# A change to a kernel

A Trainium2 kernel in raw Bass. Each change is traced through the code before it is run; then its result is given, and at the end why.

## The inputs

From the reference program:

~~~python
kernel_name = 'mk_seq_preln_d1_jaxref_r4_5a07e1'
~~~

The reference program's inputs, by name, type and shape:

~~~text
L0_attn_x: float32 [8, 1024, 256]
L0_attn_W_q: float32 [256, 256]
L0_attn_W_k: float32 [256, 256]
L0_attn_W_v: float32 [256, 256]
L0_attn_W_o: float32 [256, 256]
L0_attn_log_c: float32 []
L0_attn_beta: float32 []
L0_attn_attention_bias: float32 []
L0_ffn_kernel: bfloat16 [256, 256]
L0_ffn_input_scale: float32 [1]
L0_ffn_kernel_scale: float32 [1]
L0_ffn_bias: bfloat16 [256]
~~~

## The kernel

This version passes the check below. Parts that the changes do not touch are left out, as marked.

~~~python
import math
from contextlib import ExitStack
import concourse.bass as bass
from concourse import mybir
ALU = mybir.AluOpType
ACT = mybir.ActivationFunctionType
AX = mybir.AxisListType
F32 = mybir.dt.float32
BF16 = mybir.dt.bfloat16
I32 = mybir.dt.int32
P = 128
ACT_SET = "natural_log_exp_and_others"
EPS = 1e-5
U_EXACT = 1100.0
A_FLOOR = 1e-8
THETA_MAX = 14.4
EXPONENT_MAX = 60.0
B, S, D = 8, 1024, 256
H, DH = 16, 16
HG, HPG = 4, 4
GT = 4
GTOK = GT * P
NG = B * S // GTOK
NJ = B * HG
KT = S // P
QH = S // GTOK
VW = DH + 3
OW = DH + 2
RU = 19
Q_PARTS = (0, 0, 0, 1, 1, 2)
K_PARTS = (0, 1, 2, 0, 1, 0)
RS = RU * len(Q_PARTS)
QPJ = QH * KT
SLOTS = HG * QPJ
# ... lines 35 to 41 stand in the diff
class Steps:
    def __init__(self, eng, sem, start):
        self.eng, self.sem, self.start, self.n = eng, sem, start, 0
    def __call__(self, ins):
        ins.then_inc(self.sem, 1)
        self.n += 1
        self.eng.wait_ge(self.sem, self.start + self.n)
    def mark(self, ins):
        ins.then_inc(self.sem, 1)
        self.n += 1
    def settle(self):
        self.eng.wait_ge(self.sem, self.start + self.n)
def quantise_e4m3fn(v, steps, values, spare, spare2, out):
    steps(v.tensor_scalar(spare.bitcast(I32), values.bitcast(I32), 0x7F800000, None, ALU.bitwise_and))
    steps(v.tensor_scalar(spare, spare, 2.0 ** -6, 1.5 * 2.0 ** 20, ALU.max, ALU.mult))
    steps(v.tensor_tensor(spare2, values, spare, ALU.add))
    steps(v.tensor_tensor(out, spare2, spare, ALU.subtract))
def hold(eng, passed):
    eng.sem_inc(passed, 1)
def _sb(nc, ctx, name, shape, dt=F32):
    return ctx.enter_context(nc.sbuf_tensor(name, shape, dt))
def _sem(nc, ctx, name):
    return ctx.enter_context(nc.semaphore(name))
def emit_setup(nc, g):
    with ExitStack() as ctx:
        def sb(name, shape, dt=F32):
            return _sb(nc, ctx, name, shape, dt)
        wraw = sb("wraw", [P, 4, 2, D])
        kraw = sb("kraw", [P, 2, D], BF16)
        kval, ktmp, ktmp2 = sb("kval", [P, 2 * D]), sb("ktmp", [P, 2 * D]), sb("ktmp2", [P, 2 * D])
        srow = sb("srow", [1, 8])
        brow = sb("brow", [1, D], BF16)
# ... lines 74 to 80 left out
        with nc.Block() as block:
# ... lines 82 to 123 left out
            def _(act):
# ... lines 125 to 137 left out
                for k in range(4):
                    act.wait_ge(wt_ps, k + 1)
                    dst = g.wT[:, :, k * D:(k + 1) * D] if k < 3 else g.woT[:, :, :]
                    act.activation(dst, g.ps[:, 2 + k, :].rearrange("p (c o) -> p c o", c=2),
# ... lines 142 to 167 left out
                step(v.tensor_scalar(g.ZS, t[:, 26:27], g.ISQC, 0.5, ALU.mult, ALU.mult))
                step(v.reciprocal(g.INV_SIN, t[:, 3:4]))
                step(v.reciprocal(g.INV_SK, t[:, 4:5]))
                step(v.tensor_scalar(g.S_OUT, t[:, 3:4], t[:, 4:5], None, ALU.mult))
                v.wait_ge(k_in, 16)
                step(v.tensor_scalar(kval[:, :], kraw[:, :, :].rearrange("p c d -> p (c d)"), g.INV_SK, None,
                                     ALU.mult))
                quantise_e4m3fn(v, step, kval[:, :], ktmp[:, :], ktmp2[:, :], kval[:, :])
                step(v.tensor_scalar(ktmp[:, :], kval[:, :], 3.4028234e38 / 460.0, 0.0, ALU.mult, ALU.mult))
                step(v.tensor_tensor(g.kq[:, :, :].rearrange("p c d -> p (c d)"), kval[:, :], ktmp[:, :], ALU.add))
                step(v.memset(g.run_max[:, :], 0.0))
def project_stage(nc, ctx, g, b7_filled, b7_copied, opens, open_rdy):
    def sb(name, shape, dt=F32):
        return _sb(nc, ctx, name, shape, dt)
    PER = 29
    xt, xn = sb("xt", [P, GT, D]), sb("xn", [P, GT, D])
    stats, mv = sb("stats", [P, GT, 6]), sb("mv", [P, GT, 2])
    veps, lnv, rstd, rtmp = (sb(n, [P, GT]) for n in ("veps", "lnv", "rstd", "rtmp"))
    xnT = sb("xnT", [P, 2, GTOK])
    qkv = sb("qkv", [P, GT, 3 * H, DH])
    ss, lnss, y, y2 = (sb(n, [P, GT, 3 * H]) for n in ("ss", "lnss", "y", "y2"))
    nrm, e, rp, tn, tt, f, a = (sb(n, [P, GT, 2 * H]) for n in ("nrm", "e", "rp", "tn", "tt", "f", "a"))
    vg = sb("vg", [P, GT, H])
    qk_rows = sb("qk_rows", [P, 2, GT, H, RU])
    v_rows = sb("v_rows", [P, HG, GT, HPG, VW])
    parts = sb("parts", [P, 3, HG, GTOK], BF16)
    rest = sb("rest", [P, HG, GTOK])
    amax = sb("amax", [P, 3, 2 * H])
    amax_r, prod = sb("amax_r", [2 * H, 1]), sb("prod", [1, 3 * H])
    (x_in, var_rdy, rs0_rdy, xn_rdy, red_done, sq_rdy, ss_rdy, y0_rdy, n_rdy, vg_rdy, e_rdy, small_rdy,
     vrow_rdy, rows_rdy, hi_rdy, mid_rdy, low_rdy, T_out, v_out, d_steps, a_steps, amax_rdy, amax_steps) = (
        _sem(nc, ctx, "pr_" + n) for n in (
# ... lines 200 to 217 stand in the diff
            return 18 + k - 33
        return None
    def start_vector(v):
        v.sem_inc(xn_rdy, 1)
        v.sem_inc(v_out, 64)
        v.sem_inc(T_out, 48)
        v.sem_inc(red_done, 2)
        v.sem_inc(rows_rdy, 1)
        v.sem_inc(low_rdy, 1)
        v.sem_inc(vrow_rdy, 1)
        v.sem_inc(b7_copied, 1)
        v.memset(qk_rows[:, :, :, :, :], 0.0).then_inc(d_steps, 1)
        v.wait_ge(d_steps, 1)
        v.memset(qk_rows[:, 0, :, :, 16:17], 1.0).then_inc(d_steps, 1)
        v.memset(qk_rows[:, 1, :, :, 17:18], -1.0).then_inc(d_steps, 1)
        for hg in range(HG):
            v.tensor_scalar(v_rows[:, hg, :, :, DH:DH + 1], qk_rows[:, 0, :, 0:HPG, 17:18], g.EAB, None,
                            ALU.add).then_inc(d_steps, 1)
            v.tensor_copy(v_rows[:, hg, :, :, DH + 1:DH + 2], qk_rows[:, 0, :, 0:HPG, 17:18]).then_inc(d_steps, 1)
        v.wait_ge(d_steps, 3 + 2 * HG)
    def sync(sp, b, u, k):
        n = 2 * b + u
        if k == 0:
            sp.wait_ge(xn_rdy, n + 1)
            hold(sp, passed_sp)
            sp.dma_start(xt[:, :, :], g.x_g[bass.ds(n, 1)].rearrange("a p t d -> (a p) t d")).then_inc(x_in, 16)
        if k == 25:
            sp.wait_ge(vrow_rdy, 2 * n + 3)
            hold(sp, passed_sp)
            for hg in range(HG):
# ... lines 248 to 254 stand in the diff
                for part in range(3):
                    sp.dma_start(dst[bass.ds(4 * b, HG), part, :, u * GTOK:(u + 1) * GTOK].rearrange(
# ... lines 257 to 270 stand in the diff
                ins = pool.tensor_tensor(
# ... lines 272 to 283 stand in the diff
                    hold(pool, passed_pool)
                    pool.tensor_copy(parts[0:TR, 1, m % 4, :], rest[0:TR, m % 4, :]).then_inc(mid_rdy, 1)
                    pool.wait_ge(mid_rdy, 8 * n + m + 1)
                    pool.tensor_tensor(parts[0:TR, 2, m % 4, :], rest[0:TR, m % 4, :], parts[0:TR, 1, m % 4, :],
                                       ALU.subtract).then_inc(low_rdy, 1)
    def tensor(pe, b, u, k, second):
        idx = uses_at(u, k, second)
        if idx is None:
            return
        n = 2 * b + u
        bank = g.ps[:, 7, :]
        if idx == 0:
            pe.wait_ge(xn_rdy, n + 2)
        if idx == 2:
            pe.wait_ge(b7_copied, use(b, u, 1) + 2)
        if idx in (10, 14):
            pe.wait_ge(rows_rdy, 2 * n + (idx - 10) // 4 + 2)
            pe.wait_ge(small_rdy, n + 1)
        if idx == 18:
            pe.wait_ge(amax_rdy, 2 * b + 1)
        if idx == 19:
            pe.wait_ge(amax_rdy, 2 * b + 2)
        pe.wait_ge(b7_copied, use(b, u, idx) + 1)
        if idx < 2:
            for t in range(GT):
                ins = pe.transpose(bank[:, t * P:(t + 1) * P], xn[:, t, idx * P:(idx + 1) * P], g.ident[:, :])
        elif idx < 10:
            t, half = (idx - 2) // 2, idx % 2
            for dc in range(2):
                ins = pe.matmul(bank[:, 0:384], xnT[:, dc, t * P:(t + 1) * P],
                                g.wT[:, dc, half * 384:(half + 1) * 384], start=dc == 0, stop=dc == 1)
        elif idx < 18:
            qk, m = (idx - 10) // 4, (idx - 10) % 4
            for t in range(GT):
                ins = pe.transpose(bank[0:TR, t * P:(t + 1) * P],
                                   qk_rows[:, qk, t, m * HPG:(m + 1) * HPG, :].rearrange("p h r -> p (h r)"),
# ... lines 320 to 326 left out
    def copy(v, b, u, k, second):
        idx = uses_at(u, k, second)
        if idx is None:
# ... lines 330 to 332 left out
        v.wait_ge(b7_filled, use(b, u, idx) + 1)
        if idx < 2:
            v.tensor_copy(xnT[:, idx, :], bank).then_inc(b7_copied, 1)
        elif idx < 10:
            t, half = (idx - 2) // 2, idx % 2
            if idx == 2:
                v.wait_ge(rows_rdy, 2 * n + 1)
                v.wait_ge(vrow_rdy, 2 * n + 1)
            v.tensor_copy(qkv[:, t, 24 * half:24 * (half + 1), :].rearrange("p h d -> p (h d)"),
                          bank[:, 0:384]).then_inc(b7_copied, 1)
        elif idx < 18:
            m = idx - 10
            if m % 4 == 0:
                v.wait_ge(T_out, 48 * (2 * n + m // 4 + 1))
            v.tensor_copy(parts[0:TR, 0, m % 4, :], bank[0:TR, :]).then_inc(hi_rdy, 1)
            v.wait_ge(hi_rdy, 8 * n + m + 1)
            v.tensor_tensor(rest[0:TR, m % 4, :], bank[0:TR, :], parts[0:TR, 0, m % 4, :],
                            ALU.subtract).then_inc(b7_copied, 1)
        elif idx == 18:
            v.tensor_reduce(amax_r[:, :], bank[0:2 * H, 0:P], AX.X, ALU.max).then_inc(amax_steps, 1)
            v.wait_ge(amax_steps, 4 * b + 1)
            v.sem_inc(b7_copied, 1)
            v.sem_inc(amax_rdy, 1)
        else:
            v.tensor_copy(prod[:, 0:2 * H], bank[0:1, 0:2 * H]).then_inc(amax_steps, 1)
            v.wait_ge(amax_steps, 4 * b + 2)
            v.sem_inc(b7_copied, 1)
            v.tensor_tensor(prod[:, 2 * H:], prod[:, 0:H], prod[:, H:2 * H], ALU.mult).then_inc(amax_steps, 1)
            v.wait_ge(amax_steps, 4 * b + 3)
            v.tensor_reduce(prod[:, 0:HG], prod[:, 2 * H:].rearrange("p (g h) -> p g h", g=HG), AX.X,
                            ALU.max).then_inc(amax_steps, 1)
            v.wait_ge(amax_steps, 4 * b + 4)
# ... lines 365 to 387 stand in the diff
            step.settle()
            hold(v, passed_v)
            for t in range(GT):
# ... lines 391 to 397 stand in the diff
            step(v.tensor_tensor(rtmp[:, :], rtmp[:, :], veps[:, :], ALU.mult))
            step(v.tensor_scalar(rtmp[:, :], rtmp[:, :], -0.5, 1.5, ALU.mult, ALU.add))
            step(v.tensor_tensor(rstd[:, :], rstd[:, :], rtmp[:, :], ALU.mult))
            for t in range(GT):
# ... lines 402 to 409 stand in the diff
            if t == GT - 1:
# ... lines 411 to 417 stand in the diff
            step(v.tensor_tensor(y2[:, :, :], y2[:, :, :], ss[:, :, :], ALU.mult))
            step(v.tensor_scalar(y2[:, :, :], y2[:, :, :], -0.5, 1.5, ALU.mult, ALU.add))
            step(v.tensor_tensor(y[:, :, :], y[:, :, :], y2[:, :, :], ALU.mult))
# ... lines 421 to 427 stand in the diff
            step.mark(v.tensor_scalar(tn[:, :, :], e[:, :, :], -1.0, 1.0, ALU.mult, ALU.add))
            step(v.tensor_tensor(a[:, :, :], e[:, :, :], rp[:, :, :], ALU.mult))
            step.mark(v.tensor_tensor(tn[:, :, :], tn[:, :, :], rp[:, :, :], ALU.mult))
            step(v.tensor_tensor(a[:, :, :], a[:, :, :], rp[:, :, :], ALU.mult))
            step.mark(v.tensor_tensor(tt[:, :, :], tn[:, :, :], tn[:, :, :], ALU.mult))
            step.mark(v.tensor_tensor(f[:, :, 0:H], tn[:, :, 0:H], yqk[:, :, 0:H], ALU.mult))
            step.mark(v.scalar_tensor_tensor(f[:, :, H:], tn[:, :, H:], 2.0, yqk[:, :, H:], ALU.mult, ALU.mult))
            step(v.tensor_scalar(a[:, :, :], a[:, :, :], 4.0, A_FLOOR, ALU.mult, ALU.max))
            step(v.reciprocal(rp[:, :, :], a[:, :, :]))
            rq, rk = qk_rows[:, 0], qk_rows[:, 1]
            v.tensor_copy(rq[:, :, :, 17], tt[:, :, 0:H])
            v.tensor_copy(rq[:, :, :, 18], rp[:, :, 0:H])
            v.tensor_scalar(rk[:, :, :, 16], tt[:, :, H:], -1.0, None, ALU.mult).then_inc(small_rdy, 1)
            v.wait_ge(v_out, 64 * (n + 1))
            for hg in range(HG):
                ins = v.tensor_copy(v_rows[:, hg, :, :, DH + 2], rp[:, :, H + hg * HPG:H + (hg + 1) * HPG])
            ins.then_inc(vrow_rdy, 1)
# ... lines 445 to 451 stand in the diff
    p.stored = ((T_out, 96 * NG + 48), (v_out, 64 * NG + 64))
    p.T_out, p.v_out = T_out, v_out
    return p
def finish_stage(nc, ctx, g, prefix, b6_filled, b6_copied):
    def sb(name, shape, dt=F32):
        return _sb(nc, ctx, prefix + name, shape, dt)
    PER = 23
    o_in = sb("o_in", [P, HG, GT, HPG, OW])
    xt = sb("xt", [P, GT, D])
    rs = sb("rs", [P, HG, GT, HPG])
    on, sq = sb("on", [P, GT, H, DH]), sb("osq", [P, GT, H, DH])
    ss, lnss, y, y2 = (sb("o" + n, [P, GT, H]) for n in ("ss", "lnss", "y", "y2"))
    ocT = sb("ocT", [P, 2, GTOK])
    x1 = sb("x1", [P, GT, D])
    stats, mv = sb("stats", [P, GT, 6]), sb("mv", [P, GT, 2])
    veps, lnv, rstd, rtmp, rmax = (sb(n, [P, GT]) for n in ("veps", "lnv", "rstd", "rtmp", "rmax"))
    xb, xq = sb("xb", [P, GT, D], BF16), sb("xq", [P, GT, D], BF16)
    vf, sp1, sp2 = xt[:, :, :], on[:, :, :, :].rearrange("p t h d -> p t (h d)"), \
        sq[:, :, :, :].rearrange("p t h d -> p t (h d)")
    xqT = sb("xqT", [P, 2, GTOK], BF16)
    yb, yb2 = sb("yb", [P, GT, D], BF16), sb("yb2", [P, GT, D], BF16)
    res = sb("res", [P, GT, D])
    (f_in, rs_rdy, on_rdy, osq_rdy, oss_rdy, oy_rdy, oy2_rdy, oc_rdy, var_rdy, rs0_rdy, xb_rdy, vf_rdy, sp_rdy,
     sum_rdy, xq_rdy, yb2_rdy, res_rdy, res_out, steps_v, steps_a) = (
        _sem(nc, ctx, prefix + n) for n in (
            "in", "rs", "on", "osq", "oss", "oy", "oy2", "oc", "var", "rs0", "xb", "vf", "sp", "sum", "xq", "yb2",
# ... lines 478 to 486 stand in the diff
    def sync(sp, n, b, u, k, sums_stored):
        if k == 0:
            sp.wait_ge(res_rdy, n + 1)
            if sums_stored is not None:
                sp.wait_ge(sums_stored[u], 16 * (4 * b + 4))
            hold(sp, passed_sp)
            sp.dma_start(xt[:, :, :], g.x_g[bass.ds(n, 1)].rearrange("a p t d -> (a p) t d")).then_inc(f_in, 16)
            for hg in range(HG):
# ... lines 495 to 501 stand in the diff
    def gpsimd(pool, n, k):
        if k == 5:
            pool.wait_ge(rs_rdy, n + 1)
            for hg in range(HG):
                ins = pool.tensor_tensor(on[:, :, hg * HPG:(hg + 1) * HPG, :], o_in[:, hg, :, :, 0:DH],
                                         rs[:, hg].unsqueeze(3).broadcast_to([P, GT, HPG, DH]), ALU.mult)
            ins.then_inc(on_rdy, 1)
            pool.wait_ge(on_rdy, n + 1)
            pool.tensor_tensor(sq[:, :, :, :], on[:, :, :, :], on[:, :, :, :], ALU.mult).then_inc(osq_rdy, 1)
        if k == 11:
            pool.wait_ge(oy2_rdy, n + 1)
            pool.tensor_tensor(on[:, :, :, :].rearrange("p t h d -> p (t h) d"),
                               on[:, :, :, :].rearrange("p t h d -> p (t h) d"),
# ... lines 515 to 526 stand in the diff
    def tensor(pe, n, k, second, use):
        idx = uses_at(k, second)
        if idx is None:
            return
        bank = g.ps[:, 6, :]
        if idx == 0:
            pe.wait_ge(oc_rdy, n + 1)
        if idx == 2:
            pe.wait_ge(b6_copied, use(1) + 2)
        if idx == 4:
            pe.wait_ge(xq_rdy, n + 1)
        if idx == 5:
            pe.wait_ge(b6_copied, use(4) + 2)
        pe.wait_ge(b6_copied, use(idx) + 1)
        if idx < 2:
            for t in range(GT):
                ins = pe.transpose(bank[:, t * P:(t + 1) * P],
                                   on[:, t, idx * 8:(idx + 1) * 8, :].rearrange("p h d -> p (h d)"), g.ident[:, :])
        elif idx in (2, 3):
            for a in range(2):
                t = 2 * (idx - 2) + a
                for dc in range(2):
                    ins = pe.matmul(bank[:, a * D:(a + 1) * D], ocT[:, dc, t * P:(t + 1) * P],
                                    g.woT[:, dc, :], start=dc == 0, stop=dc == 1)
        elif idx == 4:
            for dc in range(2):
                for t in range(GT):
                    ins = pe.transpose(psb[:, dc * GTOK + t * P:dc * GTOK + (t + 1) * P],
                                       xq[:, t, dc * P:(dc + 1) * P], g.ident_b[:, :])
        else:
            for a in range(2):
                t = 2 * (idx - 5) + a
                for dc in range(2):
                    ins = pe.matmul(bank[:, a * D:(a + 1) * D], xqT[:, dc, t * P:(t + 1) * P],
                                    g.kq[:, dc, :], start=dc == 0, stop=dc == 1)
        ins.then_inc(b6_filled, 1)
    def copy(v, n, k, second, use):
        idx = uses_at(k, second)
        if idx is None:
            return
        bank = g.ps[:, 6, :]
        v.wait_ge(b6_filled, use(idx) + 1)
        if idx < 2:
            v.tensor_copy(ocT[:, idx, :], bank).then_inc(b6_copied, 1)
        elif idx in (2, 3):
            two = slice(2 * (idx - 2), 2 * (idx - 2) + 2)
            v.tensor_tensor(x1[:, two, :].rearrange("p t d -> p (t d)"),
                            xt[:, two, :].rearrange("p t d -> p (t d)"), bank, ALU.add).then_inc(b6_copied, 1)
            v.wait_ge(b6_copied, use(idx) + 2)
        elif idx == 4:
            v.tensor_copy(xqT[:, :, :], psb.rearrange("p (c n) -> p c n", c=2)).then_inc(b6_copied, 1)
        else:
            two = slice(2 * (idx - 5), 2 * (idx - 5) + 2)
            v.tensor_scalar(yb[:, two, :].rearrange("p t d -> p (t d)"), bank, g.S_OUT, None,
                            ALU.mult).then_inc(b6_copied, 1)
            v.wait_ge(b6_copied, use(idx) + 2)
            v.sem_inc(yb2_rdy, 1)
    def scalar(act, n, k):
        if k == 8:
            act.wait_ge(oss_rdy, n + 1)
# ... lines 587 to 593 stand in the diff
            act.activation(rstd[:, :], lnv[:, :], ACT.Exp, scale=-0.5).then_inc(rs0_rdy, 1)
    def vector(v, n, k):
        step = Steps(v, steps_v, PER * n + steps_before.get(k, 0))
        if k == 5:
            v.wait_ge(f_in, 80 * (n + 1))
            step(v.reciprocal(rs[:, :, :, :], o_in[:, :, :, :, DH]))
            v.sem_inc(rs_rdy, 1)
        if k == 8:
            v.wait_ge(osq_rdy, n + 1)
            step(v.tensor_reduce(ss[:, :, :], sq[:, :, :, :], AX.X, ALU.add))
            v.tensor_scalar(ss[:, :, :], ss[:, :, :], EPS * EPS, None, ALU.max).then_inc(oss_rdy, 1)
        if k == 11:
            v.wait_ge(oss_rdy, n + 1)
            v.wait_ge(oy_rdy, n + 1)
            step(v.tensor_tensor(y2[:, :, :], y[:, :, :], y[:, :, :], ALU.mult))
            step(v.tensor_tensor(y2[:, :, :], y2[:, :, :], ss[:, :, :], ALU.mult))
# ... lines 610 to 616 stand in the diff
            hold(v, passed_v)
            for t in range(GT):
# ... lines 619 to 625 stand in the diff
            step(v.tensor_tensor(rtmp[:, :], rtmp[:, :], veps[:, :], ALU.mult))
            step(v.tensor_scalar(rtmp[:, :], rtmp[:, :], -0.5, 1.5, ALU.mult, ALU.add))
            step(v.tensor_tensor(rstd[:, :], rstd[:, :], rtmp[:, :], ALU.mult))
            for t in range(GT):
                ins = v.tensor_scalar(xb[:, t, :], x1[:, t, :], mv[:, t, 0:1], rstd[:, t:t + 1],
                                      ALU.subtract, ALU.mult)
            step(ins)
            step(v.tensor_scalar(vf, xb[:, :, :], g.INV_SIN, None, ALU.mult))
# ... lines 634 to 650 stand in the diff
    return p
def emit_layer(nc, g):
    with ExitStack() as ctx:
        def sb(name, shape, dt=F32):
            return _sb(nc, ctx, name, shape, dt)
        qS = sb("qS", [P, 2, HPG, S], BF16)
        kS = sb("kS", [P, 2, HPG, S], BF16)
        vt = sb("vt", [P, 2, KT, HPG, VW])
        opens = sb("opens", [1, HG], I32)
        rqb = sb("rqb", [P, HPG, GTOK])
        U = sb("U", [P, RING, HPG, GTOK])
        OTs = sb("OTs", [P, 2, GTOK])
        Os = sb("Os", [P, 2, GT, HPG, OW])
        low = sb("low", [P, 2, HPG, GTOK], BF16)
        count = sb("count", [P, OW], BF16)
        past = sb("past", [P, 1])
        cm = sb("cm", [P, SLOTS // KT])
        red, ones_c = sb("red", [P, 2]), sb("ones_c", [P, 1])
        names = ("d_rdy", "clamped", "past_rdy", "low_rdy", "counted", "ln_done", "exp_done", "pv_done", "bc_rdy", "rqb_rdy", "m_rdy",
                 "ot_free", "max_steps", "zeroed", "opens", "b6_filled", "b6_copied", "b7_filled", "b7_copied")
        (d_rdy, clamped, past_rdy, low_rdy, counted, ln_done, exp_done, pv_done, bc_rdy, rqb_rdy, m_rdy, ot_free,
         max_steps, zeroed, open_rdy, b6_filled, b6_copied, b7_filled, b7_copied) = (
            _sem(nc, ctx, "at_" + n) for n in names)
        passed_v, passed_sp, passed_pe, passed_act = (
            _sem(nc, ctx, "at_passed_" + n) for n in ("v", "sp", "pe", "act"))
        in_rdy = [_sem(nc, ctx, f"at_in{u}") for u in range(2)]
        o_out = [_sem(nc, ctx, f"at_o_out{h}") for h in range(2)]
        IN_UNIT = 16 * (2 * len(Q_PARTS) + 1)
# ... lines 679 to 685 stand in the diff
        MISSING6 = len(order6) - len(first6)
        def use6(i, key, first):
            return first6[key] if first else len(order6) * i - MISSING6 + place6[key]
        def finish_use(i, u):
            return lambda idx: use6(i, ("finish", u, idx), False)
        def last_use(u):
            return lambda idx: use6(B, ("sums", 0), False) + 1 + 7 * u + idx
        def split(q):
            return (q // QPJ) % HG, (q % QPJ) // KT, q % KT
        def run(body, eng):
            body(0, first=True)
            with eng.Fori(1, B - 1) as i:
# ... lines 698 to 706 stand in the diff
                def load(i, u4):
                    j, u = HG * i + u4, u4 % 2
                    for buf, d, order in ((qS, g.qT_d, Q_PARTS), (kS, g.kT_d, K_PARTS)):
                        rows = d.rearrange("j c (h r) s -> j c r h s", h=HPG)
                        for n, part in enumerate(order):
                            sp.dma_start(buf[n * RU:(n + 1) * RU, u], rows[bass.ds(j, 1), part].rearrange(
                                "a r h s -> (a r) h s")).then_inc(in_rdy[u], 16)
                    sp.dma_start(vt[:, u].rearrange("p k h w -> p k (h w)"),
                                 g.v_d[bass.ds(j, 1)].rearrange("a (k p) f -> p (a k) f", p=P)).then_inc(in_rdy[u], 16)
                def load_next(i, u4):
                    j = HG * i + u4
                    sp.wait_ge(pv_done, QPJ * j + RING)
                    hold(sp, passed_sp)
                    sp.wait_ge(ln_done, QPJ * j + 1)
                    hold(sp, passed_sp)
                    if u4 == HG - 1:
                        wait_operands(i + 2)
                        load(i + 1, 0)
                    else:
                        load(i, u4 + 1)
                def wait_operands(batches):
                    sp.wait_ge(project.T_out, 192 * batches + 48)
                    hold(sp, passed_sp)
                    sp.wait_ge(project.v_out, 128 * batches + 64)
                    hold(sp, passed_sp)
                def store(i, x, first=False):
                    qh = (x + 1) % 2
                    j = HG * i + (x + 1) // 2 - 1
                    sp.wait_ge(b6_copied, use6(i, ("sums", x), first) + 2)
                    hold(sp, passed_sp)
                    sp.dma_start(g.o_d[bass.ds(j, 1), qh * GTOK:(qh + 1) * GTOK, :].rearrange(
                        "a (t p) f -> p (a t) f", p=P), Os[:, qh].rearrange("p t h w -> p t (h w)")).then_inc(o_out[qh], 16)
                def body(i, first=False, last=False):
                    for s in range(SLOTS):
# ... lines 741 to 744 left out
                        if not first:
                            for u, k in finish_slots(s):
                                finish.sync(sp, 2 * i - 2 + u, i - 1, u, k, o_out)
# ... lines 748 to 752 left out
                for u in range(2):
                    for k in range(PROJECT_SLOTS):
# ... lines 755 to 759 left out
                for u in range(2):
                    for k in range(FINISH_SLOTS):
                        finish.sync(sp, 2 * B - 2 + u, B - 1, u, k, o_out)
# ... lines 763 to 766 left out
                sp.wait_ge(finish.stored, 16 * NG + 16)
            @block.gpsimd
            def _(pool):
                def body(i, first=False, last=False):
                    for s in range(SLOTS):
                        if not first:
                            for u, k in finish_slots(s):
                                finish.pool(pool, 2 * i - 2 + u, k)
# ... lines 775 to 777 left out
                for u in range(2):
                    for k in range(PROJECT_SLOTS):
                        project.pool(pool, 0, u, k)
                run(body, pool)
                for u in range(2):
                    for k in range(FINISH_SLOTS):
                        finish.pool(pool, 2 * B - 2 + u, k)
            @block.tensor
            def _(pe):
# ... lines 787 to 816 left out
                def to_token_rows(i, x, first=False):
                    pe.wait_ge(ot_free, (SLOTS // KT) * i + x + 2)
                    pe.wait_ge(b6_copied, use6(i, ("sums", x), first) + 1)
# ... lines 820 to 830 left out
                def uses_before(i, s, first):
                    before = [key for at, _, key in order6 if at < s and (not first or key in first6)]
# ... lines 833 to 865 left out
                def later_uses(i, s, second, first, last):
                    if s % KT == 5 and not second and (s > KT or not first):
                        to_token_rows(i, s // KT, first)
                    if not first:
                        for u, k in finish_slots(s):
                            finish.tensor(pe, 2 * i - 2 + u, k, second, finish_use(i, u))
                    if not last:
                        for u, k in project_slots(s):
                            project.tensor(pe, i + 1, u, k, second)
                for u in range(2):
                    for k in range(PROJECT_SLOTS):
                        for second in range(2):
                            project.tensor(pe, 0, u, k, second)
                run(body, pe)
                to_token_rows(B, 0)
                for u in range(2):
                    for k in range(FINISH_SLOTS):
                        for second in range(2):
                            finish.tensor(pe, 2 * B - 2 + u, k, second, last_use(u))
# ... lines 885 to 887 left out
            def _(act):
# ... lines 889 to 904 left out
                def unit(i, u4, is_open, first, last):
                    for s in range(QPJ * u4, QPJ * (u4 + 1)):
# ... lines 907 to 909 left out
                        if not first:
                            for u, k in finish_slots(s):
                                finish.scalar(act, 2 * i - 2 + u, k)
# ... lines 913 to 927 left out
                for u in range(2):
                    for k in range(PROJECT_SLOTS):
                        project.scalar(act, 0, u, k)
                run(body, act)
                for u in range(2):
                    for k in range(FINISH_SLOTS):
                        finish.scalar(act, 2 * B - 2 + u, k)
            @block.vector
            def _(v):
# ... lines 937 to 950 left out
                finish.start_vector(v)
# ... lines 952 to 984 left out
                def copy_rows(i, x, first=False):
                    v.wait_ge(b6_filled, use6(i, ("sums", x), first) + 1)
# ... lines 987 to 991 left out
                    v.wait_ge(b6_copied, use6(i, ("sums", x), first) + 2)
                    v.tensor_reduce(cm[:, x:x + 1], Os[:, qh, :, :, OW - 1], AX.XY, ALU.max)
                def copies(i, s, second, first, last):
                    if s % KT == 5 and not second and (s > KT or not first):
                        copy_rows(i, s // KT, first)
                    if not first:
                        for u, k in finish_slots(s):
                            finish.copy(v, 2 * i - 2 + u, k, second, finish_use(i, u))
                    if not last:
                        for u, k in project_slots(s):
                            project.copy(v, i + 1, u, k, second)
                def unit(i, u4, is_open, first, last):
                    for s in range(QPJ * u4, QPJ * (u4 + 1)):
# ... lines 1005 to 1015 left out
                        if not first:
                            for u, k in finish_slots(s):
                                finish.vector(v, 2 * i - 2 + u, k)
# ... lines 1019 to 1039 left out
                for u in range(2):
                    for k in range(PROJECT_SLOTS):
                        for second in range(2):
                            project.copy(v, 0, u, k, second)
# ... lines 1044 to 1051 left out
                for u in range(2):
                    for k in range(FINISH_SLOTS):
                        for second in range(2):
                            finish.copy(v, 2 * B - 2 + u, k, second, last_use(u))
                        finish.vector(v, 2 * B - 2 + u, k)
# ... lines 1057 to 1064 left out
def emit_general(nc, g):
    with ExitStack() as ctx:
# ... lines 1067 to 1079 left out
        def steps(eng, body, stored=None):
            needed = eng.value_load(g.flag[0:1, 0:1], min_val=0, max_val=2 * P)
            with eng.If(needed > 0):
# ... lines 1083 to 1086 left out
                if stored is not None:
                    eng.wait_ge(stored, 16 * (NJ * HPG * KT + 1))
        with nc.Block() as block:
            @block.sync
            def _(sp):
                def body(j, h, t, n):
                    sp.wait_ge(gout, 16 * (n + 1))
                    hold(sp, passed_sp)
                    for c, part in enumerate(Q_PARTS):
                        sp.dma_start(Qs[c * RU:(c + 1) * RU, :], g.qT_d[bass.ds(j, 1), part, bass.ds(h * RU, RU),
                                                                     bass.ds(t * P, P)].rearrange(
                            "a r s -> (a r) s")).then_inc(gin, 16)
                    for c, part in enumerate(K_PARTS):
                        sp.dma_start(Ks[c * RU:(c + 1) * RU, :], g.kT_d[bass.ds(j, 1), part, bass.ds(h * RU, RU),
# ... lines 1101 to 1179 left out
def emit_finish_again(nc, g):
    with ExitStack() as ctx:
        b6_filled, b6_copied = (_sem(nc, ctx, "rf_" + n) for n in ("filled", "copied"))
        finish = finish_stage(nc, ctx, g, "rf_", b6_filled, b6_copied)
        def groups(eng, group):
            needed = eng.value_load(g.flag[0:1, 0:1], min_val=0, max_val=2 * P)
            with eng.If(needed > 0):
                with eng.Fori(0, B) as i:
                    for u in range(2):
                        for k in range(FINISH_SLOTS):
                            group(i, u, k, lambda idx: 14 * i + 7 * u + idx)
                if eng is nc.sync:
                    eng.wait_ge(finish.stored, 16 * NG + 16)
        with nc.Block() as block:
            @block.sync
            def _(sp):
                groups(sp, lambda i, u, k, use: finish.sync(sp, 2 * i + u, i, u, k, None))
            @block.gpsimd
            def _(pool):
                groups(pool, lambda i, u, k, use: finish.pool(pool, 2 * i + u, k))
            @block.tensor
            def _(pe):
                def group(i, u, k, use):
                    for second in range(2):
                        finish.tensor(pe, 2 * i + u, k, second, use)
                groups(pe, group)
            @block.scalar
            def _(act):
                act.preload_act_table_set(ACT_SET)
                groups(act, lambda i, u, k, use: finish.scalar(act, 2 * i + u, k))
            @block.vector
            def _(v):
                v.sem_inc(b6_copied, 1)
                finish.start_vector(v)
                def group(i, u, k, use):
                    for second in range(2):
                        finish.copy(v, 2 * i + u, k, second, use)
                    finish.vector(v, 2 * i + u, k)
                groups(v, group)
def layer_kernel(nc, x, W_q, W_k, W_v, W_o, log_c, beta, attention_bias, ffn_w, input_scale, kernel_scale,
                 ffn_bias, out):
    assert tuple(x.shape) == (B, S, D) and (QH, GT) == (2, 4)
# ... lines 1222 to 1226 left out
    g.qT_d = nc.dram_tensor("qT_scratch", [NJ, 3, TR, S], BF16, kind="Internal").ap()
    g.kT_d = nc.dram_tensor("kT_scratch", [NJ, 3, TR, S], BF16, kind="Internal").ap()
# ... lines 1229 to 1269 left out
~~~

## The check

Each version is built for the chip and then run in the instruction-level simulator with its race detector on. The run must end, and the outputs must be finite and agree with the reference within bounds. A version can fail by a data race, a semaphore race, a deadlock, NaN or inf, wrong values, a read of memory that it has not written, or a refusal by the build. The simulator fills memory that was never written with NaN and refuses most reads of bytes that still belong to an earlier tile.

## Change 1, to the kernel above

~~~diff
--- before.py
+++ after.py
@@ -35,7 +35,8 @@
 TR = HPG * RU
 RING = 4
 GROUP_USES = 18
-PROJECT_SLOTS, FINISH_SLOTS = 35, 31
+PROJECT_SLOTS, FINISH_SLOTS = 35, 32
+PROJECT_AT, FINISH_AT = (0, 25), (4, 32)
 FLT_MAX = 3.4028234e38
 class Shared:
     pass
@@ -200,18 +201,18 @@
             "x_in", "var", "rs0", "xn", "red_done", "sq", "ss", "y0", "n", "vg", "e", "small",
             "vrow", "rows", "hi", "mid", "low", "T_out", "v_out", "v_steps", "a_steps", "amax", "amax_steps"))
     passed_v, passed_sp, passed_pool, passed_pe = (_sem(nc, ctx, "pr_passed_" + n) for n in ("v", "sp", "pool", "pe"))
-    steps_before = {4: 0, 7: 8, 19: 12, 22: 17}
+    steps_before = {3: 0, 6: 8, 20: 12, 23: 17}
     def squares(t):
         return rest[:, 2 * (t % 2):2 * (t % 2) + 2, :].rearrange("p a n -> p (a n)")[:, 0:3 * D]
     def use(b, u, idx):
         return (2 * GROUP_USES + 2) * b + GROUP_USES * u + idx
     def uses_at(u, k, second):
-        if k == 8:
+        if k == 7:
             return second
-        if 10 <= k < 14:
-            return 2 + 2 * (k - 10) + second
-        if k in (24, 25):
-            return 10 + 2 * (k - 24) + second
+        if 8 <= k < 16 and not second:
+            return 2 + k - 8
+        if k in (25, 26):
+            return 10 + 2 * (k - 25) + second
         if k in (30, 31):
             return 14 + 2 * (k - 30) + second
         if u == 1 and k in (33, 34) and not second:
@@ -248,7 +249,7 @@
                 sp.dma_start(g.v_d[bass.ds(4 * b + hg, 1), u * GTOK:(u + 1) * GTOK, :].rearrange(
                     "b (t p) f -> p (b t) f", p=P),
                     v_rows[:, hg].rearrange("p t h w -> p t (h w)")).then_inc(v_out, 16)
-        for at, qk, dst in ((28, 0, g.qT_d), (34, 1, g.kT_d)):
+        for at, qk, dst in ((29, 0, g.qT_d), (34, 1, g.kT_d)):
             if k == at:
                 sp.wait_ge(low_rdy, 8 * n + 4 * qk + 5)
                 hold(sp, passed_sp)
@@ -257,14 +258,14 @@
                         "g p t -> p g t"), parts[0:TR, part]).then_inc(T_out, 16)
     def gpsimd(pool, b, u, k):
         n = 2 * b + u
-        if 11 <= k < 15:
-            t = k - 11
+        if k in (9, 11, 13, 15):
+            t = (k - 9) // 2
             pool.wait_ge(b7_copied, use(b, u, 3 + 2 * t) + 2)
             pool.wait_ge(red_done, 4 * n + t + 1)
             pool.wait_ge(low_rdy, 8 * n + 1)
             src = qkv[:, t].rearrange("p h d -> p (h d)")
             pool.tensor_tensor(squares(t), src, src, ALU.mult).then_inc(sq_rdy, 1)
-        if k == 20:
+        if k == 21:
             pool.wait_ge(vg_rdy, n + 1)
             pool.wait_ge(v_out, 64 * (n + 1))
             for hg in range(HG):
@@ -272,12 +273,12 @@
                     v_rows[:, hg, :, :, 0:DH], qkv[:, :, 2 * H + hg * HPG:2 * H + (hg + 1) * HPG, :],
                     vg[:, :, hg * HPG:(hg + 1) * HPG].unsqueeze(3).broadcast_to([P, GT, HPG, DH]), ALU.mult)
             ins.then_inc(vrow_rdy, 1)
-        if k == 23:
+        if k == 24:
             pool.wait_ge(small_rdy, n + 1)
             for qk, src in ((0, f[:, :, 0:H]), (1, f[:, :, H:])):
                 pool.tensor_tensor(qk_rows[:, qk, :, :, 0:DH], qkv[:, :, qk * H:(qk + 1) * H, :],
                                    src.unsqueeze(3).broadcast_to([P, GT, H, DH]), ALU.mult).then_inc(rows_rdy, 1)
-        for at, qk in ((26, 0), (32, 1)):
+        for at, qk in ((27, 0), (32, 1)):
             if k in (at, at + 1):
                 for m in (4 * qk + 2 * (k - at), 4 * qk + 2 * (k - at) + 1):
                     pool.wait_ge(b7_copied, use(b, u, 10 + m) + 2)
@@ -365,23 +366,23 @@
             v.tensor_scalar(opens[:, :], prod[:, 0:HG], EPS, None, ALU.is_gt).then_inc(open_rdy, 1)
     def scalar(act, b, u, k):
         n = 2 * b + u
-        if k == 4:
+        if k == 3:
             act.wait_ge(var_rdy, n + 1)
             act.activation(lnv[:, :], veps[:, :], ACT.Ln).then_inc(a_steps, 1)
             act.wait_ge(a_steps, 2 * n + 1)
             act.activation(rstd[:, :], lnv[:, :], ACT.Exp, scale=-0.5).then_inc(rs0_rdy, 1)
-        if k == 16:
+        if k == 17:
             act.wait_ge(ss_rdy, n + 1)
             act.activation(lnss[:, :, :], ss[:, :, :], ACT.Ln).then_inc(a_steps, 1)
             act.wait_ge(a_steps, 2 * n + 2)
             act.activation(y[:, :, :], lnss[:, :, :], ACT.Exp, scale=-0.5).then_inc(y0_rdy, 1)
-        if k == 19:
+        if k == 20:
             act.wait_ge(n_rdy, n + 1)
             act.activation(e[:, :, :], nrm[:, :, :], ACT.Exp, scale=g.M2SC).then_inc(e_rdy, 1)
     def vector(v, b, u, k):
         n = 2 * b + u
         step = Steps(v, d_steps, 3 + 2 * HG + PER * n + steps_before.get(k, 0))
-        if k == 4:
+        if k == 3:
             v.wait_ge(x_in, 16 * (n + 1))
             for t in range(GT):
                 step.mark(v.bn_stats(stats[:, t, :], xt[:, t, :]))
@@ -391,7 +392,7 @@
                 step.mark(v.bn_aggr(mv[:, t, :], stats[:, t, :]))
             step.settle()
             v.tensor_scalar(veps[:, :], mv[:, :, 1], EPS, None, ALU.add).then_inc(var_rdy, 1)
-        if k == 7:
+        if k == 6:
             v.wait_ge(rs0_rdy, n + 1)
             v.wait_ge(var_rdy, n + 1)
             step(v.tensor_tensor(rtmp[:, :], rstd[:, :], rstd[:, :], ALU.mult))
@@ -402,8 +403,8 @@
                 ins = v.tensor_scalar(xn[:, t, :], xt[:, t, :], mv[:, t, 0:1], rstd[:, t:t + 1],
                                       ALU.subtract, ALU.mult)
             ins.then_inc(xn_rdy, 1)
-        if 13 <= k < 17:
-            t = k - 13
+        if k in (11, 13, 15, 17):
+            t = (k - 11) // 2
             v.wait_ge(sq_rdy, 4 * n + t + 1)
             v.tensor_reduce(ss[:, t, :], squares(t).rearrange("p (h d) -> p h d", d=DH), AX.X,
                             ALU.add).then_inc(red_done, 1)
@@ -411,7 +412,7 @@
                 v.wait_ge(red_done, 4 * n + 6)
                 v.tensor_scalar(ss[:, :, :], ss[:, :, :], EPS * EPS, None, ALU.max).then_inc(ss_rdy, 1)
         yqk, ssqk = y[:, :, 0:2 * H], ss[:, :, 0:2 * H]
-        if k == 19:
+        if k == 20:
             v.wait_ge(y0_rdy, n + 1)
             v.wait_ge(ss_rdy, n + 1)
             step(v.tensor_tensor(y2[:, :, :], y[:, :, :], y[:, :, :], ALU.mult))
@@ -421,7 +422,7 @@
             v.tensor_tensor(nrm[:, :, :], ssqk, yqk, ALU.mult).then_inc(n_rdy, 1)
             step(v.tensor_scalar(vg[:, :, :], y[:, :, 2 * H:], g.ZS, 1.0, ALU.mult, ALU.min))
             v.tensor_scalar(vg[:, :, :], vg[:, :, :], g.EAB, None, ALU.mult).then_inc(vg_rdy, 1)
-        if k == 22:
+        if k == 23:
             v.wait_ge(e_rdy, n + 1)
             step(v.tensor_scalar(rp[:, :, :], e[:, :, :], 1.0, None, ALU.add))
             step(v.reciprocal(rp[:, :, :], rp[:, :, :]))
@@ -445,7 +446,7 @@
             step(v.tensor_reduce(amax[:, u, :], a[:, :, :].rearrange("p t h -> p h t"), AX.X, ALU.max))
             if u == 1:
                 v.tensor_tensor(amax[:, 2, :], amax[:, 0, :], amax[:, 1, :], ALU.max).then_inc(amax_rdy, 1)
-        assert step.n == {4: 8, 7: 4, 19: 5, 22: 12}.get(k, 0), (k, step.n)
+        assert step.n == {3: 8, 6: 4, 20: 5, 23: 12}.get(k, 0), (k, step.n)
     p = Shared()
     p.start_vector, p.sync, p.pool, p.tensor, p.copy, p.scalar, p.vector = (
         start_vector, sync, gpsimd, tensor, copy, scalar, vector)
@@ -478,9 +479,9 @@
             "res", "out", "steps_v", "steps_a"))
     passed_v, passed_sp = (_sem(nc, ctx, prefix + "passed_" + n) for n in ("v", "sp"))
     psb = g.ps[:, 6, :].bitcast(BF16)
-    steps_before = {5: 0, 8: 1, 11: 2, 16: 6, 19: 14, 22: 21}
+    steps_before = {5: 0, 8: 1, 11: 2, 17: 6, 20: 14, 23: 21}
     def uses_at(k, second):
-        return {(12, 0): 0, (12, 1): 1, (14, 0): 2, (14, 1): 3, (24, 0): 4, (25, 0): 5, (25, 1): 6}.get((k, second))
+        return {(12, 0): 0, (12, 1): 1, (14, 0): 2, (15, 0): 3, (25, 0): 4, (26, 0): 5, (26, 1): 6}.get((k, second))
     def start_vector(v):
         v.sem_inc(res_rdy, 1)
         v.sem_inc(res_out, 16)
@@ -495,7 +496,7 @@
                 sp.dma_start(o_in[:, hg].rearrange("p t h w -> p t (h w)"),
                              g.o_d[bass.ds(4 * b + hg, 1), u * GTOK:(u + 1) * GTOK, :].rearrange(
                                  "a (t p) f -> p (a t) f", p=P)).then_inc(f_in, 16)
-        if k == 30:
+        if k == 31:
             sp.wait_ge(res_rdy, n + 2)
             hold(sp, passed_sp)
             sp.dma_start(g.out_g[bass.ds(n, 1)].rearrange("a p t d -> (a p) t d"), res[:, :, :]).then_inc(res_out, 16)
@@ -515,12 +516,12 @@
                                y[:, :, :].rearrange("p t h -> p (t h)").unsqueeze(2).broadcast_to([P, GT * H, DH]),
                                ALU.mult).then_inc(oc_rdy, 1)
         flat = [a.rearrange("p t d -> p (t d)") for a in (vf, sp1, sp2, xq[:, :, :])]
-        if k == 22:
+        if k == 23:
             pool.wait_ge(sp_rdy, n + 1)
             pool.tensor_tensor(flat[2], flat[0], flat[1], ALU.add).then_inc(sum_rdy, 1)
             pool.wait_ge(sum_rdy, n + 1)
             pool.tensor_tensor(flat[3], flat[2], flat[1], ALU.subtract).then_inc(xq_rdy, 1)
-        if k == 27:
+        if k == 28:
             pool.wait_ge(yb2_rdy, 3 * n + 2)
             pool.tensor_tensor(yb2[:, :, :], yb[:, :, :], g.bias_b[:, :].unsqueeze(1).broadcast_to([P, GT, D]),
                                ALU.add).then_inc(yb2_rdy, 1)
@@ -587,7 +588,7 @@
             act.activation(lnss[:, :, :], ss[:, :, :], ACT.Ln).then_inc(steps_a, 1)
             act.wait_ge(steps_a, 2 * n + 1)
             act.activation(y[:, :, :], lnss[:, :, :], ACT.Exp, scale=-0.5).then_inc(oy_rdy, 1)
-        if k == 16:
+        if k == 17:
             act.wait_ge(var_rdy, n + 1)
             act.activation(lnv[:, :], veps[:, :], ACT.Ln).then_inc(steps_a, 1)
             act.wait_ge(steps_a, 2 * n + 2)
@@ -610,7 +611,7 @@
             step(v.tensor_scalar(y2[:, :, :], y2[:, :, :], -0.5, 1.5, ALU.mult, ALU.add))
             step(v.tensor_tensor(y[:, :, :], y[:, :, :], y2[:, :, :], ALU.mult))
             v.tensor_scalar(y[:, :, :], y[:, :, :], g.ZS, 1.0, ALU.mult, ALU.min).then_inc(oy2_rdy, 1)
-        if k == 16:
+        if k == 17:
             for t in range(GT):
                 step.mark(v.bn_stats(stats[:, t, :], x1[:, t, :]))
             step.settle()
@@ -619,7 +620,7 @@
                 step.mark(v.bn_aggr(mv[:, t, :], stats[:, t, :]))
             step.settle()
             v.tensor_scalar(veps[:, :], mv[:, :, 1], EPS, None, ALU.add).then_inc(var_rdy, 1)
-        if k == 19:
+        if k == 20:
             v.wait_ge(var_rdy, n + 1)
             v.wait_ge(rs0_rdy, n + 1)
             step(v.tensor_tensor(rtmp[:, :], rstd[:, :], rstd[:, :], ALU.mult))
@@ -634,17 +635,17 @@
             v.wait_ge(oc_rdy, n + 1)
             step(v.tensor_scalar(sp1.bitcast(I32), vf.bitcast(I32), 0x7F800000, None, ALU.bitwise_and))
             v.tensor_scalar(sp1, sp1, 2.0 ** -6, 1.5 * 2.0 ** 20, ALU.max, ALU.mult).then_inc(sp_rdy, 1)
-        if k == 22:
+        if k == 23:
             step(v.tensor_reduce(rmax[:, :], vf, AX.X, ALU.max, apply_absolute_value=True))
             step(v.tensor_scalar(rmax[:, :], rmax[:, :], FLT_MAX / 464.001, 0.0, ALU.mult, ALU.mult))
-        if k == 29:
+        if k == 30:
             v.wait_ge(yb2_rdy, 3 * n + 3)
             v.wait_ge(res_out, 16 * (n + 1))
             for t in range(GT):
                 ins = v.scalar_tensor_tensor(res[:, t, :], yb2[:, t, :], rmax[:, t:t + 1], x1[:, t, :],
                                              ALU.add, ALU.add)
             ins.then_inc(res_rdy, 1)
-        assert step.n == {5: 1, 8: 1, 11: 4, 16: 8, 19: 7, 22: 2}.get(k, 0), (k, step.n)
+        assert step.n == {5: 1, 8: 1, 11: 4, 17: 8, 20: 7, 23: 2}.get(k, 0), (k, step.n)
     p = Shared()
     p.start_vector, p.sync, p.pool, p.tensor, p.copy, p.scalar, p.vector, p.uses_at, p.stored = (
         start_vector, sync, gpsimd, tensor, copy, scalar, vector, uses_at, res_out)
@@ -679,7 +680,7 @@
         project = project_stage(nc, ctx, g, b7_filled, b7_copied, opens, open_rdy)
         finish = finish_stage(nc, ctx, g, "fi_", b6_filled, b6_copied)
         order6 = sorted([(5 + KT * x, 0, ("sums", x)) for x in range(SLOTS // KT)] +
-                        [(32 * u + k, second, ("finish", u, finish.uses_at(k, second))) for u in range(2)
+                        [(FINISH_AT[u] + k, second, ("finish", u, finish.uses_at(k, second))) for u in range(2)
                          for k in range(FINISH_SLOTS) for second in range(2) if finish.uses_at(k, second) is not None])
         place6 = {key: n for n, (_, _, key) in enumerate(order6)}
         first6 = {key: n for n, key in enumerate([key for _, _, key in order6 if key[0] == "sums" and key[1] > 0])}
@@ -698,9 +699,9 @@
                 body(i)
             body(B - 1, last=True)
         def project_slots(s):
-            return [(u, s - 24 * u) for u in range(2) if 0 <= s - 24 * u < PROJECT_SLOTS]
+            return [(u, s - PROJECT_AT[u]) for u in range(2) if 0 <= s - PROJECT_AT[u] < PROJECT_SLOTS]
         def finish_slots(s):
-            return [(s // 32, s % 32)] if s % 32 < FINISH_SLOTS else []
+            return [(u, s - FINISH_AT[u]) for u in range(2) if 0 <= s - FINISH_AT[u] < FINISH_SLOTS]
         with nc.Block() as block:
             @block.sync
             def _(sp):
~~~

### Trace

1. Hunks in order.
- Constants: FINISH_SLOTS 31→32; new PROJECT_AT (0,25) and FINISH_AT (4,32).
- Project `steps_before` keys, and `uses_at`: bank 7 uses move to k=7, 8..15, 25, 26, 30, 31.
- Project sync: first T_out store 28→29.
- Project gpsimd: squares at 9, 11, 13, 15; v_rows at 21; qk_rows at 24; low parts at 27, 28 (rest, parts, sq_rdy, vrow_rdy, rows_rdy, mid_rdy, low_rdy).
- Project scalar 3, 17, 20; vector 3, 6, 11/13/15/17, 20, 23, with the assert.
- Finish: `steps_before`, `uses_at` (bank 6, b6_filled, b6_copied), store at 31, gpsimd 23 and 28, scalar 17, vector 17, 20, 23, 30, with the assert.
- `order6` uses FINISH_AT[u]+k; `project_slots` and `finish_slots` use the new offsets.

2. Slot geometry. KT=8, QH=2, QPJ=16, HG=4, so SLOTS=64. Project unit 0 covers slots 0..34 and unit 1 covers 25..59. Finish unit 0 covers 4..35 and unit 1 covers 32..63. Everything lies below 64, and the new names are module constants defined before use.

3. Do the bank 7 uses keep the order of `use` = 38b+18u+idx? Unit 0: idx 0, 1 at slot 7; 2..9 at slots 8..15; 10..13 at 25, 26; 14..17 at 30, 31. Unit 1: idx 0, 1 at slot 32, idx 2 at 33, ..., 9 at 40, 10..13 at 50, 51, 14..17 at 55, 56, then 18 and 19 at 58 and 59. Unit 0 ends at 31, before unit 1 begins at 32. The order is strictly rising.

4. Is `rest` overwritten early by squares? Unit 1 t=0 sits at slot 34 and waits `low_rdy, 8 * n + 1`. Unit 0's last low_rdy increments are issued by the same engine at k=33, slot 33. The start value 1 plus 8 per unit gives 8n+1, so the wait covers every read. For t, `red_done, 4 * n + t + 1` needs reduce t-2, with start value 2: t=2 at k=13 needs reduce 0 at k=11. Reduce t at k=11+2t needs the square at 9+2t. The wait on b7_copied for idx 3+2t concerns the copy at k=9+2t, the same slot on another engine, and that copy does not depend on this square. No cycle appears here.

5. Parts buffer: low parts for qk=0 at k=27, 28; store at 29 waits 8n+5; the copy of idx 14 at k=30 waits T_out 48(2n+2). The start 48 plus 96n plus 48 meets it exactly. In qkv, idx 2 waits rows_rdy 2n+1 and vrow_rdy 2n+1, which the previous unit's two increments each supply. Those waits close the reuse.

6. Step counts. Project offsets 0, 8, 12, 17 with counts 8, 4, 5, 12 sum to 29=PER. Finish offsets 0, 1, 2, 6, 14, 21 with counts 1, 1, 4, 8, 7, 2 sum to 23=PER. Only keys moved, together with the code, so the asserts hold.

7. Finish overlap at slots 32..35: unit 0 has k=28..31, unit 1 has k=0..3. Unit 1's k=0 load waits `res_rdy, n + 1`, that is, unit 0's increment at k=30, slot 34, on vector. Sync stalls at slot 32 until vector reaches 34. Does vector need sync in between? Vector at k=30 waits `res_out, 16 * (n + 1)`, the previous unit's store, issued earlier. Sync's own attention operations in slots 32..34 are partly in left-out lines, so a hidden cycle there can be neither shown nor excluded. Similarly the last T_out store moves from slot 58 to 59, ahead of `wait_operands(i + 2)`; the slot of that call is in lines left out.

8. Bank 6 order. The list is sorted on tuples (slot, second, key). Sums sit at 5+8x: 5, 13, 21, 29, 37, 45, 53, 61. Finish unit 0 sits at 4+k: idx 0, 1 at 16; idx 2 at 18; idx 3 at 19; idx 4 at 4+25=29; idx 5, 6 at 30. Unit 1: 44, 44, 46, 47, 57, 58, 58. Slot 29, second 0, is now held by both ("sums", 3) and ("finish", 0, 4). The old finish slots were 12, 14, 24, 25, 44, 46, 56, 57, with no such tie.

9. How does the tie break? The first two fields are equal, so the keys compare, and "finish" < "sums". Places: sums0=0, sums1=1, finish idx 0..3=2..5, sums2=6, finish idx 4=7, sums3=8. But `later_uses` emits `to_token_rows(i, s // KT, first)` before the `finish.tensor` loop, and `copies` likewise calls `copy_rows` before `finish.copy`. Program order is sums3, then finish 4: opposite to the numbering.

10. Values at i=1. len(order6)=22, len(first6)=7, MISSING6=15, so use6=22-15+place. finish 4 is 14, sums3 is 15. Uses completed before slot 29: 7 in body(0) and 7 in this trip, 14 in all. The convention has b6_copied one above completed copies: `copy` waits `use(idx) + 2` for its own increment, and the repeat pass opens with `v.sem_inc(b6_copied, 1)`. So b6_copied stands at 15.

11. The tensor engine in to_token_rows executes `pe.wait_ge(b6_copied, use6(i, ("sums", x), first) + 1)`, needing 16. The sixteenth value requires the copy of finish 4, whose transposes stand later on that same tensor queue. Vector in copy_rows waits `b6_filled` at 16 while 14 fills are done, before its own finish.copy. Could another increment help? Each bank 6 use fills and copies once, and the only other source is the initial one. Both engines wait for ever. `uses_before` is partly hidden, but it only counts from the same list and adds no increment.

12. Is it reached? body(0, first=True) has no finish uses: `first6` holds only sums 1..7, so its order is sound. The Fori body at i=1 takes the branch unconditionally. The steps above found no fault certain to occur sooner.

13. Weighing: the project moves close on their waits, and the hidden sync calls remain only possible trouble. The slot 29 tie is certain on every schedule: wait 16 against a reachable 15. The forecast is a deadlock in batch trip 1.

Verdict before the run: it deadlocks (chance of passing: 3 in 100).

### Result

The version deadlocked.

~~~text
DeadlockException: Deadlock detected!
simulate(): machine quiescent with 14 timeline(s) still parked — deadlock:
  Core 0: PE waits for DVE, DVE waits for PE.
  The program has branches, so an instruction said to be still to come may never run.
  Core 0: PE is stuck at I-6192 (Matmult, kernel.py:822): at_b6_copied (Sem128) is 15 and must be >= 16. DVE I-16750 (TensorCopy, kernel.py:991) adds 1 on each pass of its loop, and DVE is stuck in that loop at I-18596; 102 more instructions would add to it.
  Core 0: DVE is stuck at I-18596 (RegisterAlu, just before kernel.py:991): at_b6_filled (Sem127) is 14 and must be >= 16. PE I-4545 (Matmult, kernel.py:822) adds 1 on each pass of its loop, and PE is stuck in that loop at I-6192; 102 more instructions would add to it.
  Core 0: ACT is stuck at I-12495 (RegisterAlu, just before kernel.py:900): at_d_rdy (Sem112) is 188 and must be >= 190. PE I-4417 (Matmult, kernel.py:798) adds 1 on each pass of its loop, and PE is stu
~~~

## Trying a fix

Steps 9 to 11 found this fault: the message's at_b6_copied at 15 against 16 and at_b6_filled at 14 against 16 are their numbers. The repair must number sums before a finish use of the same slot; the sort key is the place, since the emission order is sound.

~~~diff
--- before.py
+++ after.py
@@ -680,5 +680,5 @@
         project = project_stage(nc, ctx, g, b7_filled, b7_copied, opens, open_rdy)
         finish = finish_stage(nc, ctx, g, "fi_", b6_filled, b6_copied)
-        order6 = sorted([(5 + KT * x, 0, ("sums", x)) for x in range(SLOTS // KT)] +
+        order6 = sorted([(5 + KT * x, -1, ("sums", x)) for x in range(SLOTS // KT)] +
                         [(FINISH_AT[u] + k, second, ("finish", u, finish.uses_at(k, second))) for u in range(2)
                          for k in range(FINISH_SLOTS) for second in range(2) if finish.uses_at(k, second) is not None])
~~~

With -1 the sums of slot 29 take place 7 and finish idx 4 takes place 8, as both queues emit them. The list keeps 22 entries, and uses_before ignores the second field. No wait or increment changes in number. The remaining risk is a fault that the early deadlock hid, likely in the left-out sync calls around slots 32 to 35 or 59. The printed waits close, so a pass is expected. Chance of passing: 87 in 100.

The patched version passed the check.

The run confirms the renumbering and, in the simulator, the waits around slots 32 to 35 and 59, those in the left-out lines included; the patched version was not run on a chip. It cures the fault and gives up no printed overlap or moved slot. "The repair must number sums before" is too strong: issuing the finish use first in both `later_uses` and `copies` would agree with the old numbers, untested. The forecast's risk in left-out sync calls was a guess.

## Why change 1 failed

The rule comes from the code: a bank 6 use number must match the place where both engines issue that use, because `use6` turns places in `order6` into wait counts. On an equal slot and second field the key decides, and nothing ties that to the issue order in `later_uses` and `copies`. Before the change no finish use shared a slot with sums. By the code, a chip would hang too, since both in-order queues wait on counts that nothing supplies; not run there.

The trace in hindsight. The forecast was right, by the real cause: step 8 found the tie, step 9 the reversed order, and steps 10 and 11 the counts.

Step 1 is false in "bank 7 uses move to k=7, 8..15, 25, 26, 30, 31": `if k in (30, 31)` is an unchanged line, so those four uses did not move relative to k.

Step 10 took the initial value of `b6_copied` from the repeat pass, as the layer's own line is left out; the value printed in the message confirms it. Step 11 leaned on the partly hidden `uses_before`. The doubts of step 7, a hidden sync cycle and the place of `wait_operands`, are settled for the simulator: the patched version keeps those slots and passes.

To carry over. When a schedule is shifted and wait counts come from a sorted list of slots, look for entries that now share a slot, and compare the sort's tie-break with the order in which the engines issue those uses.
